# A change to a kernel

A Trainium2 kernel in raw Bass. Each change is traced through the code before it is run; then its result is given, and at the end why.

## The inputs

From the reference program:

~~~python
kernel_name = 'mk_decoder_postln_d2_seqx_r4_49c775'
~~~

The reference program's inputs, by name, type and shape:

~~~text
x: float32 [16, 128, 256]
ctx_1024: float32 [16, 128, 256]
L0_attn_w1_w: float32 [256, 256]
L0_attn_w1_b: float32 [256]
L0_attn_v1_w: float32 [256, 256]
L0_attn_v1_b: float32 [256]
L0_attn_w2_w: float32 [256, 256]
L0_attn_w2_b: float32 [256]
L0_attn_conv_w: float32 [256, 1, 3]
L0_attn_A: float32 [256, 16]
L0_attn_B_ssm: float32 [256, 16]
L0_attn_C_ssm: float32 [256, 16]
L0_attn_D_ssm: float32 [256]
L0_xattn_Wq: float32 [256, 256]
L0_xattn_Wk: float32 [256, 256]
L0_xattn_Wv: float32 [256, 256]
L0_xattn_Wo: float32 [256, 256]
L0_xattn_bo: float32 [256]
L0_ffn_Wr: float32 [256, 16]
L0_ffn_br: float32 [16]
L0_ffn_W1: float32 [16, 256, 1024]
L0_ffn_b1: float32 [16, 1024]
L0_ffn_W2: float32 [16, 1024, 256]
L0_ffn_b2: float32 [16, 256]
L1_attn_ln1_g: float32 [256]
L1_attn_ln1_b: float32 [256]
L1_attn_Wk: float32 [256, 256]
L1_attn_Wv: float32 [256, 256]
L1_attn_Wr: float32 [256, 256]
L1_attn_Wo: float32 [256, 256]
L1_attn_time_decay: float32 [256]
L1_attn_time_first: float32 [256]
L1_attn_mix_k: float32 [256]
L1_attn_mix_v: float32 [256]
L1_attn_mix_r: float32 [256]
L1_attn_ln2_g: float32 [256]
L1_attn_ln2_b: float32 [256]
L1_attn_Wfk: float32 [256, 1024]
L1_attn_Wfv: float32 [1024, 256]
L1_attn_Wfr: float32 [256, 256]
L1_xattn_gamma_x: float32 [256]
L1_xattn_beta_x: float32 [256]
L1_xattn_gamma_l: float32 [256]
L1_xattn_beta_l: float32 [256]
L1_xattn_Wq: float32 [256, 512]
L1_xattn_Wkv: float32 [256, 1024]
L1_xattn_Wo: float32 [512, 256]
L1_ffn_gate_weight: float32 [32, 256]
L1_ffn_gate_bias: float32 [32]
L1_ffn_w_gate: float32 [32, 256, 128]
L1_ffn_w_up: float32 [32, 256, 128]
L1_ffn_w_down: float32 [32, 128, 256]
L1_ffn_shared_w_gate: float32 [256, 128]
L1_ffn_shared_w_up: float32 [256, 128]
L1_ffn_shared_w_down: float32 [128, 256]
L1_ffn_anchor_w_gate: float32 [16, 256, 64]
L1_ffn_anchor_w_up: float32 [16, 256, 64]
L1_ffn_anchor_w_down: float32 [16, 64, 256]
~~~

## The kernel

This version passes the check below. Parts that the changes do not touch are left out, as marked.

~~~python
from collections import deque
from contextlib import ExitStack
import numpy as np
import concourse.bass as bass
from concourse import mybir
ALU = mybir.AluOpType
ACT = mybir.ActivationFunctionType
AX = mybir.AxisListType
F32 = mybir.dt.float32
F16 = mybir.dt.float16
I32 = mybir.dt.int32
U32 = mybir.dt.uint32
NBT = 16
UNITS = ((0, 4), (4, 4), (8, 3), (11, 2), (13, 2), (15, 1))
ROOMS = (0, 0, 0, 1, 0, 2)
D = 256
EPS = 1e-5
NT0 = 47
NT1 = 127
NTA = 32
ROW0 = 2048 + 2048 + 8
ROW1 = 256 + 256 + 256
ROWX = 258
YS = 128 * (NT1 + NTA)
ROWA = 128 + 128 + 256
PIECES = ((("w1", 256), ("v1", 256), ("w2", 256)),
          (("q0", 256), ("k0", 256), ("v0", 256), ("o0", 256)),
          (("k1", 256), ("v1r", 256), ("r1", 256), ("o1", 256), ("fr", 256), ("fk", 1024)),
          (("q2", 512), ("kv2", 1024)),
          (("r0", 16), ("sg", 128), ("su", 128), ("gw", 32)))
WCOLS = {}
WIDTH = []
for _i, _piece in enumerate(PIECES):
    _at = 0
    for _n, _w in _piece:
        WCOLS[_n] = (_i, _at, _w)
        _at += _w
    WIDTH.append(_at)
VEC = ["w1_b", "v1_b", "cw0", "cw1", "cw2", "Dss", "g1", "b1", "td", "tf", "mk", "mv", "mr", "g2", "b2",
       "gx", "bx", "gl", "bl"]
CST = {}
_at = 0
# ... lines 43 to 46 left out
NC = _at
ROWS = ["w2_b", "bo", "br", "gb"]
class Engine:
    def __init__(self, sem, chained):
        self.q, self.sem, self.n, self.seen, self.chained = [], sem, 0, {}, chained
    def wait(self, *handles):
        for sem, value in handles:
            if self.seen.get(id(sem), 0) < value:
                self.seen[id(sem)] = value
                self.q.append((sem, value))
    def __call__(self, fn, *a, w=(), sig=True, free=False, **kw):
        self.wait(*w)
        if self.chained and self.n and not free:
            self.wait((self.sem, self.n))
        if sig:
            self.n += 1
            self.q.append((fn, a, kw, self.sem, 1))
        else:
            self.q.append((fn, a, kw, None, 0))
        return (self.sem, self.n)
    def dma(self, fn, out, in_, lane, w=(), **kw):
        self.wait(*w)
        if lane.n:
            self.wait((lane.sem, lane.n))
        lane.n += 16
        self.q.append((fn, (out, in_), kw, lane.sem, 16))
        return (lane.sem, lane.n)
    def gather(self, fn, out, src, idx, lane, w=()):
        self.wait(*w)
        if lane.n:
            self.wait((lane.sem, lane.n))
        lane.n += 16
        self.q.append((fn, (out, None, src, bass.IndirectOffsetOnAxis(ap=idx, axis=0)), {}, lane.sem, 16))
        return (lane.sem, lane.n)
    def scatter(self, fn, dst, idx, src, lane, w=()):
        self.wait(*w)
        if lane.n:
            self.wait((lane.sem, lane.n))
        lane.n += 16
        self.q.append((fn, (dst, bass.IndirectOffsetOnAxis(ap=idx, axis=0), src, None), {}, lane.sem, 16))
        return (lane.sem, lane.n)
    def dma_at(self, index, most, size, out, src, lane, w=()):
        self.wait(*w)
        if lane.n:
            self.wait((lane.sem, lane.n))
        lane.n += 16
        def run(eng):
            at = eng.value_load(index, min_val=0, max_val=most)
            eng.dma_start(out, src[bass.ds(at * size, size), :]).then_inc(lane.sem, 16)
        self.q.append((run,))
        return (lane.sem, lane.n)
    def copy_at(self, index, most, size, out, src, w=()):
        self.wait(*w)
        self.n += 1
        def run(eng):
            at = eng.value_load(index, min_val=0, max_val=most)
            eng.tensor_copy(out, src[:, bass.ds(at * size, size)]).then_inc(self.sem, 1)
        self.q.append((run,))
        return (self.sem, self.n)
    def emit(self, eng):
        for item in self.q:
            if len(item) == 1:
                item[0](eng)
            elif len(item) == 2:
                eng.wait_ge(item[0], item[1])
            else:
                fn, a, kw, sem, n = item
                ins = fn(*a, **kw)
                if n:
                    ins.then_inc(sem, n)
class Lane:
    def __init__(self, sem):
        self.sem, self.n = sem, 0
class Slots:
    def __init__(self, items):
        self.q = deque((i, ()) for i in items)
    def get(self):
        return self.q.popleft()
    def put(self, item, *handles):
        self.q.append((item, handles))
def pipeline(items, every=1):
    live, items, n = [], deque(items), 0
    while items or live:
        if items and n % every == 0:
            live.append(items.popleft())
        live = [g for g in live if next(g, "end") != "end"]
        n += 1
def build(nc, ins, out):
    with ExitStack() as ctx:
        nsem = [0]
        def sem():
            nsem[0] += 1
            return ctx.enter_context(nc.semaphore(f"s{nsem[0]}"))
        T = Engine(sem(), False)
        V = Engine(sem(), True)
        A = Engine(sem(), False)
        G = Engine(sem(), True)
        S = Engine(sem(), False)
        v, a, p, t, s = nc.vector, nc.scalar, nc.gpsimd, nc.tensor, nc.sync
        arena = ctx.enter_context(nc.sbuf_tensor("arena", [128, 53200], F32))
        top, limit = [0], [53200]
        banks = [ctx.enter_context(nc.psum_tensor(f"bank{i}", [128, 512], F32)) for i in range(8)]
        def alloc(n):
            at = top[0]
            top[0] += (n + 15) // 16 * 16
            assert top[0] <= limit[0], top[0]
            return arena[:, at:at + n]
        def view(ap, off, dims, p0=0, p1=128):
            base = ap[p0:p1, off:off + 1]
            return bass.AP(tensor=base.tensor, offset=base.offset, ap=[list(base.ap[0])] + [list(d) for d in dims])
        def barrier():
            marks = [(e.sem, e.n) for e in (T, V, A, G)]
            for e in (T, V, A, G, S):
                e.wait(*marks)
        def mm(o, l, r, start, stop, w=(), sig=False):
            return T(t.matmul, o, l, r, start=start, stop=stop, w=w, sig=sig, skip_group_check=True)
        def tr(o, i, idn, w=(), sig=False):
            return T(t.transpose, o, i, idn, w=w, sig=sig)
        def sbc(e, n):
            return e[:, n:n + 1]
        X = alloc(16 * D)
        XT = alloc(2 * 2048)
        vec = alloc(2 * len(VEC))
        cst = alloc(NC)
        rows = alloc(D * len(ROWS))
        abc = alloc(96)
        wo2_at = top[0]
        wo2 = alloc(4 * D)
        wfv = alloc(8 * D)
        wsd = alloc(D)
        b2r = alloc(D)
        stats = Slots([alloc(48) for _ in range(6)])
        W, marks = [None] * 5, [0] * 6
        for i in (4, 3, 2, 1, 0):
            marks[i + 1] = top[0]
            W[i] = alloc(2 * WIDTH[i])
        marks[0] = top[0]
        def wcol(name, kc, c0=0, n=None):
            i, at, width = WCOLS[name]
            n = width if n is None else n
            return W[i][:, kc * WIDTH[i] + at + c0:kc * WIDTH[i] + at + c0 + n]
        def vcol(name, kc):
            i = 2 * VEC.index(name) + kc
            return vec[:, i:i + 1]
        def cc(name, i=0, n=None):
            at, width = CST[name]
            return cst[:, at + i:at + i + (width - i if n is None else n)]
        def row(name, dims, n=0):
            return view(rows, D * ROWS.index(name) + n, dims)
        ident = cc("ident")
        xv = ins["x"].rearrange("(g b t) f -> g t b f", g=4, b=4)
        cv = ins["ctx"].rearrange("(g b t) f -> g t b f", g=4, b=4)
        def load_w(i):
            return S.dma(s.dma_start, view(W[i], 0, [[WIDTH[i], 2], [1, WIDTH[i]]]), ins[f"w{i}"].rearrange("(k p) n -> p k n", p=128), Lane(sem()))
        h_abc = S.dma(s.dma_start, abc[:, 0:96], ins["abc"], Lane(sem()))
        h_vec = S.dma(s.dma_start, vec[:, 0:2 * len(VEC)], ins["vec"], Lane(sem()))
        h_cst = S.dma(s.dma_start, cst, ins["cst"], Lane(sem()))
        h_x, h_w = [], [None] * 5
        for g in range(4):
            h_x.append(S.dma(s.dma_start, view(X, g * 1024, [[256, 4], [1, 256]]), xv[g], Lane(sem())))
            if g == 0:
                h_w[0] = load_w(0)
        h_rows = S.dma(s.dma_start, rows, ins["rows"], Lane(sem()))
        for e in (T, V, A, G):
            e.wait(h_cst)
        ps = Slots(range(8))
        def bank(i):
            return banks[i][:, :]
# ... lines 215 to 231 left out
        def to_feature(src, w, nb=4, nk=2):
            got = []
            for kc in range(nk):
                bk, bw = ps.get()
                T.wait(*w, *bw)
                for b in range(nb):
                    h = tr(bank(bk)[:, b * 128:(b + 1) * 128], src(b, kc), ident, sig=(b == nb - 1))
                got.append((kc, bk, h))
            return got
        top[0] = marks[0]
        P = alloc(4096)
        tmpA = alloc(32)
        K = alloc(2 * 256)
# ... lines 245 to 250 left out
        kd = nc.dram_tensor("kd", [256, 256], F32, kind="Internal").ap()
# ... lines 252 to 276 left out
        def load_toeplitz(q):
            tb, tw = mP.get()
            src = bass.AP(tensor=kd.tensor, offset=q * 16 * 256, ap=[[1, 128], [256, 16], [1, 128]])
            return tb, S.dma(s.dma_start, view(tb, 0, [[128, 16], [1, 128]]), src, lanes[q % 5], w=[h_kd, *tw])
        toeplitz = deque(load_toeplitz(q) for q in range(5))
        def phase_a(g):
# ... lines 283 to 331 left out
            yield
        pipeline([phase_a(g) for g in range(4)])
        T.wait(*h_xc.values(), h_pad)
        ssm_h = []
        turned = cy
        def state_space(q):
# ... lines 338 to 359 left out
            yield
        pipeline([state_space(q) for q in range(16)])
        for i in (1, 4, 2):
            h_w[i] = load_w(i)
        h_late = [S.dma(s.dma_start, view(wo2, 0, [[256, 4], [1, 256]]), ins["wo2"].rearrange("(k p) n -> p k n", p=128), Lane(sem())),
                  S.dma(s.dma_start, view(wfv, 0, [[256, 8], [1, 256]]), ins["wfv"].rearrange("(k p) n -> p k n", p=128), Lane(sem())),
                  S.dma(s.dma_start, wsd, ins["wsd"], Lane(sem())),
                  S.dma(s.dma_start, b2r[0:16, :], ins["b2"], Lane(sem()))]
        h_w[3] = load_w(3)
        zt = Slots([P[:, i * 1024:(i + 1) * 1024] for i in range(2)])
        h_x1 = {}
        def phase_b(g):
# ... lines 372 to 388 left out
                ps.put(bk, hv)
            zt.put(z, h)
            yield
            h_x1[g] = yield from layernorm(lambda b: X[:, g * 1024 + b * 256:g * 1024 + b * 256 + 256], lambda b: X[:, g * 1024 + b * 256:g * 1024 + b * 256 + 256], 4)
            yield
        pipeline([phase_b(g) for g in range(4)])
        barrier()
        top[0] = 50912
        mx, posi0, held = alloc(128), alloc(32), alloc(2048)
        yg = Slots([held[:, i * 256:(i + 1) * 256] for i in range(8)])
        lg, pr, mi, idf, sm1 = (held[:, at:at + n] for at, n in ((0, 256), (256, 256), (512, 128), (640, 32), (672, 64)))
        OH = held[:, 736:992].bitcast(F16)
        xd0 = nc.dram_tensor("xd0", [2048, 256], F32, kind="Internal").ap()
        h_xd = []
        top[0], limit[0] = marks[1], 50912
        none = alloc(1462)
        V(v.memset, none, 0.0, free=True)
        xs1 = nc.dram_tensor("xs1", [(32 * 17 + 1) * 128, ROWX], F32, kind="Internal").ap()
        xsa = nc.dram_tensor("xsa", [(16 * 17 + 1) * 128, ROWX], F32, kind="Internal").ap()
        ys1 = nc.dram_tensor("ys1", [YS + 7 * 2048, 256], F32, kind="Internal").ap()
        fills = deque([(xsa, 2176 * e, 2176) for e in range(16)] + [(xs1, 2176 * e, 2176) for e in range(32)] + [(xsa, 16 * 2176, 128), (xs1, 32 * 2176, 128)])
        fl = [Lane(sem()) for _ in range(3)]
        h_fill = []
        def fill_zeros(src, width, w):
            if fills:
                dst, at, n = fills.popleft()
                k = n // 128 * ROWX // width
                to = bass.AP(tensor=dst.tensor, offset=at * ROWX, ap=[[k * width, 128], [width, k], [1, width]])
                h_fill.append(S.dma(s.dma_start, to, view(src, 0, [[0, k], [1, width]]), fl[len(h_fill) % 3], w=[w]))
        ctxb = Slots([alloc(1024) for _ in range(2)])
        cT = Slots([alloc(1024) for _ in range(2)])
        qm = Slots([alloc(2048) for _ in range(2)])
        kT = Slots([alloc(1024) for _ in range(2)])
        Vb = Slots([alloc(4 * 512) for _ in range(2)])
        oT = Slots([alloc(1024) for _ in range(2)])
        pe = Slots([alloc(512) for _ in range(8)])
        mq = Slots([alloc(128) for _ in range(3)])
        mT = Slots([alloc(128) for _ in range(2)])
        rc = Slots([alloc(256) for _ in range(2)])
        sel = alloc(576)
        h_sel = S.dma(s.dma_start, sel, ins["sel"], Lane(sem()))
        clane = [Lane(sem()) for _ in range(2)]
        for i in range(2):
            vb, _ = Vb.get()
# ... lines 433 to 438 left out
        def softmax_block(bk, h, nh, nk, m, mo):
            V(v.tensor_reduce, m[:, mo:mo + nh], view(bank(bk), 0, [[nk, nh], [1, nk]]), AX.X, ALU.max, w=[h], free=True)
            b1, bw = sb.get()
            h = V(v.tensor_tensor, view(b1, 0, [[nk, nh], [1, nk]]), view(bank(bk), 0, [[nk, nh], [1, nk]]), view(m, mo, [[1, nh], [0, nk]]), ALU.subtract, w=bw)
            ps.put(bk, h)
            yield
            h = A(a.activation, b1, b1, ACT.Exp, w=[h])
            return b1, h
        def turn_block(b1, h):
            bk, bw = ps.get()
            T.wait(h, *bw)
            for j in range(4):
                h = tr(bank(bk)[:, j * 128:(j + 1) * 128], b1[:, j * 128:(j + 1) * 128], ident, sig=(j == 3))
            sb.put(b1, h)
            b2, bw = pt.get()
            h = A(a.activation, b2, bank(bk), ACT.Copy, w=[h, *bw])
            ps.put(bk, h)
            return b2, h
        C = [dict() for _ in range(4)]
        def xrow(g):
            return lambda b: X[:, (4 * g + b) * 256:(4 * g + b) * 256 + 256]
        def load_c(g):
            cb, cw = ctxb.get()
            C[g]["ctx"] = cb, S.dma(s.dma_start, view(cb, 0, [[256, 4], [1, 256]]), cv[g], clane[g % 2], w=cw)
        def pre_c(g):
            c = C[g]
# ... lines 465 to 513 left out
        def parts(g, b):
            q, k = C[g]["q"], C[g]["k"]
            keys = [[k[32 * r:32 * r + 32, m * 512 + b * 128:m * 512 + b * 128 + 128] for r in range(4)] for m in range(2)]
            ques = [[q[32 * r:32 * r + 32, j * 512 + b * 128:j * 512 + b * 128 + 128] for r in range(4)] for j in range(4)]
            return keys, ques
        def four():
            got = [ps.get() for _ in range(4)]
            for _, bw in got:
                T.wait(*bw)
            return [i for i, _ in got]
# ... lines 524 to 538 left out
        def turned_max(m, hm):
            bk, bw = ps.get()
            h = tr(bank(bk)[:, 0:128], m, ident, w=[hm, *bw], sig=True)
            mq.put(m, h)
            mt, w = mT.get()
            hm = A(a.activation, mt, bank(bk)[:, 0:128], ACT.Copy, w=[h, *w])
            ps.put(bk, hm)
            return mt, hm
# ... lines 547 to 592 left out
        def logits(c0, nb, name, E, hx):
            for kc, bk, h in to_feature(lambda b, kc: X[:, (c0 + b) * 256 + kc * 128:(c0 + b) * 256 + kc * 128 + 128], [hx], nb):
                h = A(a.activation, XT[:, kc * 2048 + c0 * 128:kc * 2048 + (c0 + nb) * 128], bank(bk)[:, 0:128 * nb], ACT.Copy, w=[h])
                ps.put(bk, h)
            yield
            bk, bw = ps.get()
            T.wait(h, *bw)
            for b in range(nb):
                c = c0 + b
                for kc in range(2):
                    h = mm(bank(bk)[:, b * E:b * E + E], XT[:, kc * 2048 + c * 128:kc * 2048 + c * 128 + 128], wcol(name, kc), kc == 0, kc == 1, sig=(b == nb - 1 and kc == 1))
            return bk, h
        def choose_c(g):
            h_xd.append(S.dma(s.dma_start, xd0[512 * g:512 * g + 512, :].rearrange("(c p) f -> p c f", p=128), view(X, g * 1024, [[256, 4], [1, 256]]), Lane(sem()), w=[h_x1[g]]))
            T.wait(h_w[4])
            bk, h = yield from logits(4 * g, 4, "r0", 16, h_x1[g])
            l3, p3 = view(lg, 64 * g, [[16, 4], [1, 16]]), view(pr, 64 * g, [[16, 4], [1, 16]])
            h = V(v.tensor_tensor, l3, view(bank(bk), 0, [[16, 4], [1, 16]]), row("br", [[0, 4], [1, 16]]), ALU.add, w=[h, h_rows])
# ... lines 611 to 620 left out
            for fn, d in ((v.max, None), (v.max_index, mi.bitcast(U32))):
                for c in range(4 * g, 4 * g + 4):
                    if d is None:
                        V(fn, mx[:, 8 * c:8 * c + 8], pr[:, 16 * c:16 * c + 16], free=c > 4 * g)
                    else:
                        V(fn, d[:, 8 * c:8 * c + 8], mx[:, 8 * c:8 * c + 8], pr[:, 16 * c:16 * c + 16], free=c > 4 * g)
            V(v.tensor_copy, view(idf, 8 * g, [[2, 4], [1, 2]]), view(mi.bitcast(U32), 32 * g, [[8, 4], [1, 2]]))
            C[g]["oh"] = V(v.tensor_tensor, view(OH, 128 * g, [[16, 8], [1, 16]]), view(idf, 8 * g, [[1, 8], [0, 16]]), view(cc("iota"), 0, [[0, 8], [1, 16]]), ALU.is_equal)
        def post_c(g):
# ... lines 630 to 632 left out
            for b2 in range(2):
# ... lines 634 to 643 left out
                yield
            h_x1[g] = yield from layernorm(xrow(g), xrow(g), 4)
            yield
            yield from choose_c(g)
            yield
        def nothing():
            yield
        for g in range(2):
            load_c(g)
        for _ in pre_c(0):
            pass
        pre, post, es, slot = None, None, None, [0]
        def fill():
            if post:
                next(post, None)
            if pre and slot[0] % 3 != 2:
                next(pre, None)
            slot[0] += 1
        for n in range(16):
            g, b = n // 4, n % 4
            if b == 0:
                for _ in pre or ():
                    pass
                pre, slot[0] = (pre_c(g + 1) if g < 3 else None), 0
            m, hm = maxima(g, b)
            if n:
                values((n - 1) // 4, (n - 1) % 4, es)
            fill()
            if n and b == 0:
                for _ in post or ():
                    pass
                post = post_c(g - 1)
            for _ in range(1 + n % 2):
                fill_zeros(none, 1462, hm)
            mt, hm = turned_max(m, hm)
            fill()
            es = powers(g, b, mt, hm)
            fill()
        values(3, 3, es)
        for _ in post:
            pass
        for _ in post_c(3):
            pass
        barrier()
        top[0] = marks[2]
        tri16 = alloc(64).bitcast(F16)
        ones16 = alloc(64).bitcast(F16)
        def route(E, KK, NT, OH, oh_h, keep, spare, big, o):
            for n, sz in (("posi", 16 * KK), ("exp", NT), ("gidx", NT)):
                o[n] = o[n] if n in o else keep(sz)
            first = spare(48 * E)
            o["ex"], o["cs"], o["t16"] = (first[:, i * 16 * E:(i + 1) * 16 * E] for i in range(3))
            for n, sz in (("ti", E), ("te", E),
                          ("pos", 16 * KK), ("hl", 16 * KK), ("cmp", NT), ("iok", 64 * KK)):
                o[n] = spare(sz)
            iok = o["iok"].bitcast(F16)
            V(v.tensor_copy, tri16, cc("tri"))
            V(v.tensor_copy, ones16, cc("ones"), free=True)
            hm = V(v.tensor_copy, view(iok, 0, [[KK, 128], [1, KK]]), view(cc("iota"), 0, [[1, 128], [0, KK]]), free=True)
            b1, w1 = ps.get()
            b2, w2 = ps.get()
            T.wait(hm, oh_h, *w1, *w2)
            for lhs, bk in ((ones16, b2), (tri16, b1)):
                for kk in range(KK):
                    h = mm(bank(bk)[:, 0:16 * E], lhs, view(OH, kk * E, [[KK * E, 16], [1, E]]), kk == 0, kk == KK - 1, sig=True)
                if bk == b2:
                    h2 = h
            yield
            ec = [[16, E], [1, 16]]
            V(v.tensor_copy, view(o["cs"], 0, ec), view(bank(b2), 0, [[1, E], [E, 16]]), w=[h2])
# ... lines 714 to 718 left out
            V(v.tensor_reduce, o["ti"], view(o["t16"], 0, ec), AX.X, ALU.add)
            h1 = V(v.tensor_tensor_scan, o["te"], cc("ones", 0, E), o["ti"], 0.0, ALU.mult, ALU.add)
            yield
            b3, w3 = ps.get()
            h3 = tr(bank(b3)[0:E, 0:128], o["te"], ident, w=[h1, *w3], sig=True)
            V(v.tensor_tensor, o["ti"], o["te"], o["ti"], ALU.subtract)
            ex3 = view(o["ex"], 0, [[1, 16], [16, E]])
            V(v.scalar_tensor_tensor, ex3, view(o["ti"], 0, [[0, 16], [1, E]]), 128.0, ex3, ALU.mult, ALU.add)
            hb = V(v.tensor_tensor, ex3, view(bank(b1), 0, [[E, 16], [1, E]]), ex3, ALU.add, w=[h])
            ps.put(b1, hb)
            ps.put(b2, hb)
            h3 = V(v.tensor_scalar, o["cmp"][0:E, :], cc("iota", 0, NT)[0:E, :], bank(b3)[0:E, 0:1], None, ALU.is_ge, w=[h3])
            h3 = mm(bank(b3)[:, 128:128 + NT], cc("ones")[0:E, :], o["cmp"][0:E, :], True, True, w=[h3], sig=True)
            yield
            V(v.tensor_tensor, view(big, 0, [[KK * E, 16], [E, KK], [1, E]]), view(OH, 0, [[KK * E, 16], [E, KK], [1, E]]), view(o["ex"], 0, [[1, 16], [0, KK], [16, E]]), ALU.mult)
            yield
            V(v.tensor_reduce, o["pos"], view(big, 0, [[E, 16 * KK], [1, E]]), AX.X, ALU.add)
            yield
            pi, ti, hl = o["posi"].bitcast(I32), o["pos"].bitcast(I32), o["hl"].bitcast(F16)
            n = 16 * KK
            V(v.tensor_copy, pi, o["pos"])
            V(v.tensor_scalar, ti, pi, 7, None, ALU.logical_shift_right)
            V(v.tensor_copy, hl[:, 0:n], ti)
            V(v.tensor_scalar, ti, pi, 127, None, ALU.bitwise_and)
            V(v.tensor_copy, hl[:, n:2 * n], ti)
            o["hexp"] = V(v.tensor_scalar, o["exp"].bitcast(I32), bank(b3)[:, 128:128 + NT], float(E - 1), None, ALU.min, w=[h3])
            ps.put(b3, o["hexp"])
            yield
            n_in = min(3, 48 * E // (128 * KK))
            bufs = Slots([first[:, i * 128 * KK:(i + 1) * 128 * KK] for i in range(n_in)] + [spare(128 * KK) for _ in range(3 - n_in)])
            bk, bw = ps.get()
            T.wait(*bw)
            todo = None
            def products(c, b, lo, hi, h, h0):
                T.wait(h, h0)
                for kk in range(KK):
                    h = mm(bank(bk)[:, 0:NT], view(lo, kk, [[KK, 128]]), view(hi, kk, [[KK, NT]]), c == 0 and kk == 0, c == 15 and kk == KK - 1, sig=True)
                bufs.put(b, h)
                return h
            for c in range(16):
                if todo:
                    products(*todo)
                b, w = bufs.get()
                lo, hi = b.bitcast(F16)[:, 0:128 * KK], b.bitcast(F16)[:, 128 * KK:(128 + NT) * KK]
                h = V(v.tensor_tensor, view(hi, 0, [[KK, NT], [1, KK]]), view(iok, 0, [[KK, NT], [1, KK]]), view(hl, c * KK, [[0, NT], [1, KK]]), ALU.is_equal, w=w, free=c > 0)
                h0 = V(v.tensor_tensor, view(lo, 0, [[KK, 128], [1, KK]]), view(iok, 0, [[KK, 128], [1, KK]]), view(hl, n + c * KK, [[0, 128], [1, KK]]), ALU.is_equal, free=True)
                h = A(a.activation, hi, hi, ACT.Copy, scale=cc("tok", c, 1), w=[h])
                todo = (c, b, lo, hi, h, h0)
                yield
            h = products(*todo)
            o["h"] = V(v.tensor_copy, o["gidx"].bitcast(I32), bank(bk)[:, 0:NT], w=[h], free=True)
            ps.put(bk, o["h"])
            yield
        ys0 = nc.dram_tensor("ys0", [NT0 * 128, 256], F32, kind="Internal").ap()
        Gm = alloc(256)
        GT = XT[:, 0:2048]
        h = C[3]["oh"]
        r = {"posi": posi0}
        r["big"] = alloc(512)
        for _ in route(16, 2, NT0, OH, h, alloc, alloc, r["big"], r):
            pass
        V(v.tensor_tensor, view(r["big"], 0, [[32, 16], [16, 2], [1, 16]]), view(OH, 0, [[32, 16], [16, 2], [1, 16]]), view(mx, 0, [[8, 16], [1, 2], [0, 16]]), ALU.mult)
        hg = V(v.tensor_reduce, Gm.rearrange("p (c e) -> p c e", c=16), view(r["big"], 0, [[32, 16], [1, 16], [16, 2]]), AX.X, ALU.add)
        for g in range(4):
            bk, bw = ps.get()
            T.wait(hg, *bw)
            for b in range(4):
                h = tr(bank(bk)[0:16, b * 128:(b + 1) * 128], Gm[:, (4 * g + b) * 16:(4 * g + b) * 16 + 16], ident, sig=(b == 3))
            h_gt = V(v.tensor_copy, GT[0:16, g * 512:(g + 1) * 512], bank(bk)[0:16, :], w=[h], free=True)
            ps.put(bk, h_gt)
        wring = Slots([alloc(ROW0) for _ in range(5)])
        xring = Slots([alloc(256) for _ in range(5)])
        xtr = Slots([alloc(256) for _ in range(2)])
        hr = Slots([XT[:, 2048:3072], XT[:, 3072:4096], alloc(1024)])
        yr = Slots([alloc(256) for _ in range(3)])
        wl = [Lane(sem()) for _ in range(8)]
        xl = [Lane(sem()) for _ in range(8)]
        yl = [Lane(sem()) for _ in range(3)]
        G.wait(r["h"], *h_xd)
        S.wait(r["hexp"])
        exps, gidx = r["exp"].bitcast(I32), r["gidx"].bitcast(I32)
        wbank = ins["bank0"]
        h_ys, first = [], []
        def tile0(i):
            wt, ww = wring.get()
            hw = S.dma_at(exps[0:1, i:i + 1], 15, 128, wt, wbank, wl[i % 5], w=[*ww, *first[i - 1:i]])
            xt_, xw = xring.get()
            hx = G.gather(p.indirect_dma_start, xt_, xd0, gidx[:, i:i + 1], xl[i % 5], w=xw)
            if i < 4:
                first.append(hx)
            yield
            yield
            bk, bw = ps.get()
            T.wait(hx, *bw)
            for j in range(2):
                h = tr(bank(bk)[:, j * 128:(j + 1) * 128], xt_[:, j * 128:(j + 1) * 128], ident, sig=(j == 1))
            xring.put(xt_, h)
            xt2, xw = xtr.get()
            h = V(v.tensor_copy, xt2, bank(bk)[:, 0:256], w=[h, *xw], free=True)
            ps.put(bk, h)
            yield
            T.wait(h, hw)
            hb, hbw = hr.get()
            for mg in range(2):
                bk, bw = ps.get()
                T.wait(*bw)
                hs = []
                for m in range(4):
                    mm_ = 4 * mg + m
                    for j in range(2):
                        h = mm(bank(bk)[:, m * 128:(m + 1) * 128], wt[:, 1024 * j + 128 * mm_:1024 * j + 128 * mm_ + 128], xt2[:, j * 128:(j + 1) * 128], j == 0, j == 1, sig=(m == 3 and j == 1))
                for m in range(4):
                    mm_ = 4 * mg + m
                    o_, i_ = hb[:, mm_ * 128:(mm_ + 1) * 128], bank(bk)[:, m * 128:(m + 1) * 128]
                    if mg:
                        hh = V(v.tensor_scalar, o_, i_, sbc(wt, 4096 + mm_), 0.0, ALU.add, ALU.max, w=[h, *hbw], free=True)
                    else:
                        hh = A(a.activation, o_, i_, ACT.Relu, bias=sbc(wt, 4096 + mm_), w=[h, *hbw])
                if mg:
                    h1 = hh
                else:
                    h0 = hh
                ps.put(bk, hh)
            xtr.put(xt2, h)
            yield
            yield
            bk, bw = ps.get()
            T.wait(h0, h1, *bw)
            for m in range(8):
                h = mm(bank(bk)[:, 0:256], hb[:, m * 128:(m + 1) * 128], wt[:, 2048 + m * 256:2048 + m * 256 + 256], m == 0, m == 7, sig=(m == 7))
            wring.put(wt, h)
            hr.put(hb, h)
            yb, yw = yr.get()
            h = A(a.activation, yb, bank(bk)[:, 0:256], ACT.Copy, w=[h, *yw])
            ps.put(bk, h)
            h = S.dma(s.dma_start, ys0[i * 128:(i + 1) * 128, :], yb, yl[i % 3], w=[h])
            yr.put(yb, h)
            h_ys.append(h)
            yield
        pipeline([tile0(i) for i in range(NT0)])
        for e in (T, V, A, G):
            e.wait(*h_ys[-3:])
        G.wait(*h_ys)
        barrier()
        cl = [Lane(sem()) for _ in range(8)]
        posi = posi0.bitcast(I32)
        def comb0(g):
            got = {}
            for b in range(4):
                c = 4 * g + b
                for kk in range(2):
                    buf, w = yg.get()
                    got[b, kk] = (buf, G.gather(p.indirect_dma_start, buf, ys0, posi[:, 2 * c + kk:2 * c + kk + 1], cl[2 * b + kk], w=w))
                if b == 1:
                    yield
            yield
            hx = []
            for b2 in range(2):
                bk, bw = ps.get()
                T.wait(h_gt, *bw, *h_late)
                for b in range(2):
                    c = 4 * g + 2 * b2 + b
                    h = mm(bank(bk)[:, b * 256:(b + 1) * 256], GT[0:16, c * 128:(c + 1) * 128], b2r[0:16, :], True, True, sig=(b == 1))
                xx = X[:, g * 1024 + b2 * 512:g * 1024 + b2 * 512 + 512]
# ... lines 883 to 891 left out
            yield
            yield from layernorm(xrow(g), xrow(g), 4)
        top[0] = marks[2]
        dec = alloc(1024)
        sm2 = alloc(32)
        xnb = Slots([alloc(1024) for _ in range(2)])
        XN = Slots([alloc(2 * 516) for _ in range(2)])
# ... lines 899 to 906 left out
        XI = Slots([alloc(1024) for _ in range(2)])
        kk_ = Slots([alloc(4096)])
        rl = Slots([alloc(512) for _ in range(3)])
        th = Slots([alloc(512) for _ in range(2)])
        none = alloc(ROWX)
        V(v.memset, none, 0.0, free=True)
        tdc = [vec[:, 2 * VEC.index("td"):2 * VEC.index("td") + 2]]
        h = A(a.activation, sm2[:, 0:2], tdc[0], ACT.Exp)
# ... lines 915 to 919 left out
        for _ in range(2):
# ... lines 921 to 923 left out
        def affine(src, hs, gn, bn):
            xn, xw = XN.get()
            for kc, bk, h in to_feature(src, [hs]):
                hn = V(v.tensor_scalar, view(xn, 516 * kc + 1, [[129, 4], [1, 128]]), view(bank(bk), 0, [[128, 4], [1, 128]]), vcol(gn, kc), vcol(bn, kc), ALU.mult, ALU.add, w=[h, *xw], free=True)
                ps.put(bk, hn)
            return xn, hn, h
        def phase_e(g):
            xg = lambda b: X[:, (4 * g + b) * 256:(4 * g + b) * 256 + 256]
            yield from comb0(g)
            xb, xw = xnb.get()
            h = yield from layernorm(xg, lambda b: xb[:, b * 256:(b + 1) * 256], 4, w=xw)
            fill_zeros(none, ROWX, (V.sem, V.n))
            yield
            fill_zeros(none, ROWX, (T.sem, T.n))
            xn, hn, h = affine(lambda b, kc: xb[:, b * 256 + kc * 128:b * 256 + kc * 128 + 128], h, "g1", "b1")
            xnb.put(xb, h)
            mixed = []
# ... lines 941 to 1070 left out
        pipeline([phase_e(g) for g in range(4)], every=2)
# ... lines 1072 to 1074 left out
        XB = Slots([alloc(6 * ROWX) for _ in range(2)])
        wd = alloc(224)
        h_wd = S.dma(s.dma_start, wd, ins["wd"], Lane(sem()))
        def chooser(nb):
            got = [alloc(n * nb) for n in (32, 32, 32, 4, 16, 16, 4, 8, 8, 6)] + [alloc(96 * nb).bitcast(F16), alloc(8 * nb).bitcast(F16)]
            return got + [alloc(192 * nb), alloc(32), alloc(nb), alloc(32 * nb), alloc(16 * nb), alloc(7 * nb)]
# ... lines 1081 to 1095 left out
        LT = Slots([alloc(2048) for _ in range(2)])
# ... lines 1097 to 1106 left out
        F = [dict() for _ in range(4)]
        FB = [dict() for _ in range(16)]
# ... lines 1109 to 1186 left out
        def half_f(g, b, hf):
# ... lines 1188 to 1222 left out
            for e, hn in es:
                bk, bw = ps.get()
                T.wait(hn, *bw)
                for i in range(4):
                    h = tr(bank(bk)[:, i * 128:(i + 1) * 128], e[:, i * 128:(i + 1) * 128], ident, sig=(i == 3))
# ... lines 1228 to 1332 left out
        def place(c0, nb, hx, hp, ht):
# ... lines 1334 to 1339 left out
            hc = A(a.activation, view(b, 256, [[ROWX, nb], [1, 2]]), view(wd, 14 * c0 + 12, [[14, nb], [1, 2]]), ACT.Copy, w=[h_wd])
            hs = [G.scatter(p.indirect_dma_start, xsa, at[:, 6 * nb + c:6 * nb + c + 1], b[:, ROWX * c:ROWX * c + ROWX], sl[c], w=[hc, hp]) for c in range(nb)]
            h_sa.extend(hs)
            XB.put(b, *hs)
            yield
            for c in range(nb):
# ... lines 1346 to 1349 left out
                for kk in range(6):
                    hs.append(G.scatter(p.indirect_dma_start, xs1, at[:, 6 * c + kk:6 * c + kk + 1], b[:, ROWX * kk:ROWX * kk + ROWX], sl[kk], w=[hc, hp]))
                    if kk % 2:
                        yield
# ... lines 1354 to 1371 left out
        def post_f(g, b):
# ... lines 1373 to 1382 left out
            yield
            h = yield from layernorm(lambda _b: xg, lambda _b: xg, 1)
            yield
            for u, (c0, nb) in enumerate(UNITS):
                if c0 + nb == 4 * g + b + 1:
                    yield from choose_f(u, c0, nb, h)
                    yield
        items = [pre_f(0)] + [nothing() for _ in range(7)] + [keys_f(0, 0)] + [nothing() for _ in range(6)]
        last = None
        for g in range(4):
            for b in range(4):
                blocks = [half_f(g, b, 0), half_f(g, b, 1)]
                n = 4 * g + b + 1
                blocks.insert(0, keys_f(n // 4, n % 4) if n < 16 else nothing())
                blocks.insert(2, post_f(*last) if last else nothing())
                if b == 0 and g < 3:
                    blocks.insert(2, pre_f(g + 1))
                items += blocks
                last = (g, b)
        WB = arena[:, marks[4]:marks[4] + 32 * ROW1]
        h_wb, r1 = [], {}
        def load_experts():
            i = len(h_wb)
            h_wb.append(S.dma(s.dma_start, view(WB, 4 * i * ROW1, [[ROW1, 4], [1, ROW1]]), ins["bank1"][512 * i:512 * (i + 1), :].rearrange("(e p) n -> p e n", p=128), Lane(sem()), w=[r1["h"]] if i >= 4 else ()))
        def early():
            yield
            S.wait((T.sem, T.n), (V.sem, V.n), (A.sem, A.n), (G.sem, G.n))
            for i in range(4):
                load_experts()
        pipeline(items + [nothing() for _ in range(3)] + [early(), post_f(*last)] + [nothing() for _ in range(5)] + [shared(g) for g in range(4)])
        for _ in placing[-1]:
            pass
        barrier()
        limit[0] = 45216
        top[0] = marks[4] + 32 * ROW1
        old = arena[:, wo2_at:wo2_at + 3072]
        aring = Slots([old[:, i * ROWA:(i + 1) * ROWA] for i in range(6)] + [spare])
        yr = Slots([alloc(256) for _ in range(4)])
        xring = Slots([alloc(ROWX) for _ in range(6)])
        wbufs = [alloc(ROW1) for _ in range(3)]
        aring.put(wbufs[2][:, 0:ROWA])
        xt4 = Slots(range(2))
        xtr = Slots([rooms[0][12][:, i * 256:(i + 1) * 256] for i in range(3)])
        hr = Slots([rooms[0][0], rooms[0][1]])
        twd = alloc(2 * (NTA + NT1))
        def tables(E, NT, run, o):
            cnt, t16, ti, te = alloc(E), sh1[:, 0:16 * E], alloc(E), alloc(E)
            o["exp"], o["blk"] = alloc(NT), alloc(NT)
            V(v.scalar_tensor_tensor, cnt, cc("iota", 0, E), -2176.0, run, ALU.mult, ALU.add)
            V(v.tensor_tensor, view(t16, 0, [[16, E], [1, 16]]), view(cnt, 0, [[1, E], [0, 16]]), view(cc("iota128"), 0, [[0, E], [1, 16]]), ALU.is_gt)
            V(v.tensor_reduce, ti, view(t16, 0, [[16, E], [1, 16]]), AX.X, ALU.add)
            h = V(v.tensor_tensor_scan, te, cc("ones", 0, E), ti, 0.0, ALU.mult, ALU.add)
            yield
            bk, bw = ps.get()
            T.wait(h, *bw)
            tr(bank(bk)[0:E, 0:128], te, ident)
            h = tr(bank(bk)[0:E, 128:256], ti, ident, sig=True)
            tT, cmp_ = sh2[0:E, 0:256], sh2[0:E, 256:256 + NT]
            h = V(v.tensor_copy, tT, bank(bk)[0:E, 0:256], w=[h])
            ps.put(bk, h)
            h = V(v.tensor_scalar, cmp_, cc("iota", 0, NT)[0:E, :], tT[:, 0:1], None, ALU.is_ge)
            yield
            bk, bw = ps.get()
            T.wait(h, *bw)
            mm(bank(bk)[:, 0:NT], cc("ones")[0:E, :], cmp_, True, True)
            h = mm(bank(bk)[:, 128:128 + NT], tT[:, 128:256], cmp_, True, True, sig=True)
            j = sh3[:, 0:NT]
            V(v.tensor_tensor, j, cc("iota", 0, NT), bank(bk)[:, 128:128 + NT], ALU.subtract, w=[h])
            V(v.tensor_scalar, o["exp"].bitcast(I32), bank(bk)[:, 0:NT], float(E - 1), None, ALU.min, free=True)
            h = V(v.scalar_tensor_tensor, j, bank(bk)[:, 0:NT], 17.0, j, ALU.mult, ALU.add)
            ps.put(bk, h)
            o["h"] = V(v.tensor_scalar, o["blk"].bitcast(I32), j, 17.0 * E, None, ALU.min)
            yield
        sh1, sh2, sh3 = (WB[:, 24576 - 512 * (i + 1):24576 - 512 * i] for i in range(3))
        ra = {}
        h_y = []
        xl1, yl1 = [Lane(sem()) for _ in range(6)], [Lane(sem()) for _ in range(4)]
        def scale_row(n, xt_, hx):
            tw = twd[:, 2 * n:2 * n + 2]
            V(v.tensor_copy, tw[:, 0:1], xt_[:, 256:257], w=[hx], free=True)
            return tw, V(v.scalar_tensor_tensor, tw.bitcast(I32)[:, 1:2], cc("part"), 128.0 * n, xt_[:, 257:258], ALU.add, ALU.max, free=True)
        def send(n, tw, yb, h, hd):
            h = G.scatter(p.indirect_dma_start, ys1, tw.bitcast(I32)[:, 1:2], yb, yl1[n % 4], w=[h, hd])
            yr.put(yb, h)
            h_y.append(h)
        def anchors(i):
            exps, blks = ra["exp"].bitcast(I32), ra["blk"].bitcast(I32)
            two = (2 * i, 2 * i + 1)
            xs = []
            for n in two:
                xt_, xw = xring.get()
                xs.append((xt_, S.dma_at(blks[0:1, n:n + 1], 17 * 16, 128, xt_[:, 0:ROWX], xsa, xl1[n % 6], w=[ra["h"], *xw])))
            yield
            ws = []
            for n in two:
                wt, ww = aring.get()
                E = S if n % 4 == 3 else A
                ws.append((wt, E.dma_at(exps[0:1, n:n + 1], 15, 128, wt[:, 0:ROWA], ins["banka"], wl[n % 8], w=[ra["h"], *ww])))
            if i % 2 and len(h_wb) < 8:
                load_experts()
            yield
# ... lines 1484 to 1489 left out
            tws = []
            for n, (xt_, hx) in zip(two, xs):
                tws.append(scale_row(n, xt_, hx))
                xring.put(xt_, h, tws[-1][1])
# ... lines 1494 to 1518 left out
            for k, n in enumerate(two):
                tw, hd = tws[k]
                yb, yw = yr.get()
                if k:
                    h = V(v.tensor_scalar, yb, bank(got[k][0])[:, 0:256], tw[:, 0:1], None, ALU.mult, w=[hs[k], hd, *yw], free=True)
                else:
                    h = A(a.activation, yb, bank(got[k][0])[:, 0:256], ACT.Copy, scale=tw[:, 0:1], w=[hs[k], hd, *yw])
                ps.put(got[k][0], h)
                send(n, tw, yb, h, hd)
            yield
        def tile1(i, n):
            exps, blks = r1["exp"].bitcast(I32), r1["blk"].bitcast(I32)
            xt_, xw = xring.get()
            hx = S.dma_at(blks[0:1, i:i + 1], 17 * 32, 128, xt_[:, 0:ROWX], xs1, xl1[n % 6], w=[r1["h"], *xw])
            yield
            yield
            bk, bw = ps.get()
            T.wait(hx, *bw)
            for j in range(2):
                h = tr(bank(bk)[:, j * 128:(j + 1) * 128], xt_[:, j * 128:(j + 1) * 128], ident, sig=(j == 1))
            tw, hd = scale_row(n, xt_, hx)
            xring.put(xt_, h, hd)
            xt2, xw = xtr.get()
            h = A(a.activation, xt2, bank(bk)[:, 0:256], ACT.Copy, w=[h, *xw])
            ps.put(bk, h)
            yield
            wt, ww = wring.get()
            hw = V.copy_at(exps[0:1, i:i + 1], 31, ROW1, wt, WB, w=[*ww, *h_wb])
            yield
            bk, bw = ps.get()
            T.wait(h, hw, *bw)
            for u in range(2):
                for j in range(2):
                    h = mm(bank(bk)[:, u * 128:(u + 1) * 128], wt[:, (2 * u + j) * 128:(2 * u + j) * 128 + 128], xt2[:, j * 128:(j + 1) * 128], j == 0, j == 1, sig=(u == 1 and j == 1))
            xtr.put(xt2, h)
            hb, hbw = hr.get()
            h = A(a.activation, hb, bank(bk)[:, 0:128], ACT.Silu, w=[h, *hbw])
            yield
            h = V(v.tensor_tensor, hb, bank(bk)[:, 128:256], hb, ALU.mult, w=[h], free=True)
            ps.put(bk, h)
            yield
            bk, bw = ps.get()
            h = mm(bank(bk)[:, 0:256], hb, wt[:, 512:768], True, True, w=[h, *bw], sig=True)
            wring.put(wt, h)
            hr.put(hb, h)
            yb, yw = yr.get()
            h = A(a.activation, yb, bank(bk)[:, 0:256], ACT.Copy, scale=tw[:, 0:1], w=[h, hd, *yw])
            ps.put(bk, h)
            send(n, tw, yb, h, hd)
            yield
        for _ in tables(16, NTA, runa, ra):
            pass
        S.wait(*h_sa)
        items = [tables(32, NT1, run1, r1)]
        pipeline(items + [anchors(i) for i in range(NTA // 2)])
        assert len(h_sh) == 4 and len(h_wb) == 8
        S.wait(*h_s1)
        V.wait(r1["h"])
        wring = Slots([])
        for _ in range(2):
            n4, w = xt4.get()
            wring.put(wbufs[n4], *w)
        wring.put(wbufs[2], *[h for _, w in aring.q for h in w])
        for b, w in (XB.get(), XB.get()):
            for i in range(2):
                wring.put(b[:, i * ROW1:(i + 1) * ROW1], *w)
        pipeline([tile1(i, NTA + i) for i in range(NT1)])
        S.wait(*h_y)
        S.wait((V.sem, V.n))
        yg = Slots([WB[:, i * 1792:(i + 1) * 1792] for i in range(6)])
        acc = Slots([xtr.get()[0] for i in range(3)])
        cl = [Lane(sem()) for _ in range(6)]
        ol = [Lane(sem()) for _ in range(3)]
        h_out = []
        def comb1(c):
            b, w = yg.get()
            hb = S.dma(s.dma_start, b, ys1[YS + 896 * c:YS + 896 * (c + 1), :].rearrange("(p k) f -> p (k f)", k=7), cl[c % 6], w=w)
            yield
            yield
            yield
            yield
            xx = X[:, c * 256:(c + 1) * 256]
            ht = G(p.tensor_tensor, b[:, 1536:1792], b[:, 1280:1536], b[:, 1536:1792], ALU.add, w=[hb])
            bk, bw = ps.get()
            T.wait(hb, h_sh[c // 4], *h_late, *bw)
            mm(bank(bk)[:, 0:256], ident, xx, True, False)
            mm(bank(bk)[:, 0:256], XT[:, c * 128:(c + 1) * 128], wsd, False, False)
            for kk in range(5):
# ... lines 1607 to 1611 left out
            ac, aw = acc.get()
            h = yield from layernorm(lambda b: xx, lambda b: ac, 1, w=[hx, *aw])
            h = S.dma(s.dma_start, out[c * 128:(c + 1) * 128, :], ac, ol[c % 3], w=[h])
            acc.put(ac, h)
            h_out.append(h)
            yield
        pipeline([comb1(c) for c in range(16)])
        S.wait(*h_out)
        block = ctx.enter_context(nc.Block())
        @block.sync
        def _(e):
            S.emit(e)
        @block.tensor
        def _(e):
            T.emit(e)
        @block.vector
        def _(e):
            V.emit(e)
        @block.scalar
        def _(e):
            A.emit(e)
        @block.gpsimd
        def _(e):
            G.emit(e)
def constants():
    c = np.zeros((128, NC), np.float32)
    def put(name, val):
        at, w = CST[name]
        c[:, at:at + w] = val
    r = np.arange(128)
    put("ident", np.eye(128))
# ... lines 1643 to 1658 left out
def destinations():
    r = np.arange(128)
    wd = np.zeros((128, 16, 7, 2), np.float32)
    wd[:, :, 6, 0] = 0.1
    wd[:, :, :, 1] = YS + 896 * np.arange(16)[None, :, None] + 7 * r[:, None, None] + np.arange(7)[None, None, :]
    return wd.reshape(128, 224)
def selectors():
    r = np.arange(128)
    lines = (r[:, None] % 32 == np.arange(4)[None, :])[:, :, None].repeat(128, 2).reshape(128, 512)
    halves = np.broadcast_to(np.arange(32)[None, :] < 16, (128, 32))
    return np.concatenate([lines, halves, ~halves], 1).astype(np.float32)
def kernel(**inputs):
    import concourse.bacc as bacc
    from concourse.bass_utils import run_bass_kernel_spmd as run
    I = {k: np.asarray(x) for k, x in inputs.items()}
    cat = lambda xs: np.ascontiguousarray(np.concatenate(xs, 1))
# ... lines 1675 to 1703 left out
    ins = {k: nc.dram_tensor(f"in_{k}", x.shape, mybir.dt.from_np(x.dtype), kind="ExternalInput").ap() for k, x in arrays.items()}
    out = nc.dram_tensor("out_x", (2048, 256), F32, kind="ExternalOutput").ap()
# ... lines 1706 to 1709 left out
~~~

## The check

Each version is built for the chip and then run in the instruction-level simulator with its race detector on. The run must end, and the outputs must be finite and agree with the reference within bounds. A version can fail by a data race, a semaphore race, a deadlock, NaN or inf, wrong values, a read of memory that it has not written, or a refusal by the build. The simulator fills memory that was never written with NaN and refuses most reads of bytes that still belong to an earlier tile.

## Change 1, to the kernel above

~~~diff
--- before.py
+++ after.py
@@ -1,5 +1,5 @@
 from collections import deque
-from contextlib import ExitStack
+from contextlib import ExitStack, contextmanager
 import numpy as np
 import concourse.bass as bass
 from concourse import mybir
@@ -18,6 +18,8 @@
 NT0 = 47
 NT1 = 127
 NTA = 32
+LIKELY0 = 41
+LIKELY1 = 114
 ROW0 = 2048 + 2048 + 8
 ROW1 = 256 + 256 + 256
 ROWX = 258
@@ -103,12 +105,22 @@
             eng.tensor_copy(out, src[:, bass.ds(at * size, size)]).then_inc(self.sem, 1)
         self.q.append((run,))
         return (self.sem, self.n)
-    def emit(self, eng):
-        for item in self.q:
+    def emit(self, eng, q=None):
+        for item in self.q if q is None else q:
             if len(item) == 1:
                 item[0](eng)
             elif len(item) == 2:
                 eng.wait_ge(item[0], item[1])
+            elif len(item) == 6:
+                count, least, most, body, had, gets = item
+                at = eng.value_load(count, min_val=0, max_val=most)
+                with eng.If(at > least):
+                    self.emit(eng, body)
+                with eng.Else():
+                    if gets:
+                        if had:
+                            eng.wait_ge(self.sem, had)
+                        eng.sem_inc(self.sem, gets)
             else:
                 fn, a, kw, sem, n = item
                 ins = fn(*a, **kw)
@@ -162,6 +174,18 @@
             return T(t.matmul, o, l, r, start=start, stop=stop, w=w, sig=sig, skip_group_check=True)
         def tr(o, i, idn, w=(), sig=False):
             return T(t.transpose, o, i, idn, w=w, sig=sig)
+        @contextmanager
+        def where_more(count, least, most, h):
+            engines = (T, V, A, G, S)
+            outer = []
+            for e in engines:
+                e.wait(h)
+                outer.append((e.q, e.n, dict(e.seen)))
+                e.q = []
+            yield
+            for e, (q, n, seen) in zip(engines, outer):
+                q.append((count, least, most, e.q, n, e.n - n))
+                e.q, e.seen = q, seen
         def sbc(e, n):
             return e[:, n:n + 1]
         X = alloc(16 * D)
@@ -175,6 +199,7 @@
         wfv = alloc(8 * D)
         wsd = alloc(D)
         b2r = alloc(D)
+        counts = alloc(2).bitcast(I32)
         stats = Slots([alloc(48) for _ in range(6)])
         W, marks = [None] * 5, [0] * 6
         for i in (4, 3, 2, 1, 0):
@@ -407,6 +432,8 @@
         xsa = nc.dram_tensor("xsa", [(16 * 17 + 1) * 128, ROWX], F32, kind="Internal").ap()
         ys1 = nc.dram_tensor("ys1", [YS + 7 * 2048, 256], F32, kind="Internal").ap()
         fills = deque([(xsa, 2176 * e, 2176) for e in range(16)] + [(xs1, 2176 * e, 2176) for e in range(32)] + [(xsa, 16 * 2176, 128), (xs1, 32 * 2176, 128)])
+        ys0 = nc.dram_tensor("ys0", [NT0 * 128, 256], F32, kind="Internal").ap()
+        h_tail = S.dma(s.dma_start, ys0[LIKELY0 * 128:, :].rearrange("(p k) f -> p (k f)", p=128), view(none, 0, [[0, NT0 - LIKELY0], [1, 256]]), Lane(sem()), w=[(V.sem, V.n)])
         fl = [Lane(sem()) for _ in range(3)]
         h_fill = []
         def fill_zeros(src, width, w):
@@ -766,10 +793,10 @@
                 todo = (c, b, lo, hi, h, h0)
                 yield
             h = products(*todo)
+            o["hn"] = V(v.tensor_copy, counts[:, 0:1], o["te"][:, E - 1:E])
             o["h"] = V(v.tensor_copy, o["gidx"].bitcast(I32), bank(bk)[:, 0:NT], w=[h], free=True)
             ps.put(bk, o["h"])
             yield
-        ys0 = nc.dram_tensor("ys0", [NT0 * 128, 256], F32, kind="Internal").ap()
         Gm = alloc(256)
         GT = XT[:, 0:2048]
         h = C[3]["oh"]
@@ -855,10 +882,19 @@
             yr.put(yb, h)
             h_ys.append(h)
             yield
-        pipeline([tile0(i) for i in range(NT0)])
+        pipeline([tile0(i) for i in range(LIKELY0)])
+        with where_more(counts[0:1, 0:1], LIKELY0, NT0, r["hn"]):
+            kept = wl
+            wl, xl, yl = ([Lane(sem()) for _ in range(n)] for n in (5, 5, 3))
+            S.wait(h_tail)
+            pipeline([tile0(i) for i in range(LIKELY0, NT0)])
+            V.wait(*h_ys[LIKELY0:])
+            V(v.memset, r["exp"][:, 0:1], 0.0)
+        wl = kept
+        del h_ys[LIKELY0:]
         for e in (T, V, A, G):
             e.wait(*h_ys[-3:])
-        G.wait(*h_ys)
+        G.wait(h_tail, *h_ys)
         barrier()
         cl = [Lane(sem()) for _ in range(8)]
         posi = posi0.bitcast(I32)
@@ -1432,6 +1468,7 @@
             V(v.tensor_tensor, view(t16, 0, [[16, E], [1, 16]]), view(cnt, 0, [[1, E], [0, 16]]), view(cc("iota128"), 0, [[0, E], [1, 16]]), ALU.is_gt)
             V(v.tensor_reduce, ti, view(t16, 0, [[16, E], [1, 16]]), AX.X, ALU.add)
             h = V(v.tensor_tensor_scan, te, cc("ones", 0, E), ti, 0.0, ALU.mult, ALU.add)
+            o["hn"] = V(v.tensor_copy, counts[:, 1:2], te[:, E - 1:E])
             yield
             bk, bw = ps.get()
             T.wait(h, *bw)
@@ -1582,7 +1619,15 @@
         for b, w in (XB.get(), XB.get()):
             for i in range(2):
                 wring.put(b[:, i * ROW1:(i + 1) * ROW1], *w)
-        pipeline([tile1(i, NTA + i) for i in range(NT1)])
+        pipeline([tile1(i, NTA + i) for i in range(LIKELY1)])
+        known = len(h_y)
+        with where_more(counts[0:1, 1:2], LIKELY1, NT1, r1["hn"]):
+            xl1, yl1 = [Lane(sem()) for _ in range(6)], [Lane(sem()) for _ in range(4)]
+            pipeline([tile1(i, NTA + i) for i in range(LIKELY1, NT1)])
+            V.wait(*h_y[known:])
+            V(v.memset, r1["exp"][:, 0:1], 0.0)
+        del h_y[known:]
+        barrier()
         S.wait(*h_y)
         S.wait((V.sem, V.n))
         yg = Slots([WB[:, i * 1792:(i + 1) * 1792] for i in range(6)])
~~~

### Trace

1. The hunks, in order.
- The imports gain `contextmanager`.
- New constants: `LIKELY0 = 41`, `LIKELY1 = 114`.
- `emit` takes a queue and handles 6-tuples: load a count, `If` runs a body, `Else` waits and bumps the engine's own semaphore.
- `where_more` captures the five queues.
- `counts = alloc(2)` shifts later arena addresses by 16 words.
- `ys0` is declared earlier. `h_tail` zeroes its rows 41*128 onward from `none`.
- `route` writes `counts[:, 0:1]` and sets `o["hn"]`.
- `tile0` is split 41 + 6, with new lanes for the 6. `G.wait` gains `h_tail`.
- `tables` writes `counts[:, 1:2]` for both calls.
- `tile1` is split 114 + 13, with new lanes, then `barrier()`.

2. `emit` dispatch. Existing items have length 1 (`run`), 2 (a wait) and 5 (an instruction). A 6-tuple `(count, least, most, e.q, n, e.n - n)` collides with none of them and unpacks in the same order as `count, least, most, body, had, gets`.

3. Capture. `outer.append((e.q, e.n, dict(e.seen)))` copies `seen`, and the body then mutates the live one. Does a wait met only inside the body hide a later necessary wait? `e.q, e.seen = q, seen` restores the copy, so later code re-emits its waits. `e.n` is left advanced, which the else path has to match.

4. Else path arithmetic. Say V has 900 signals at entry and the body adds 60. Else does `wait_ge(V.sem, 900)` then `sem_inc(V.sem, 60)`, giving 960, which equals `V.n`. Could the bump overtake instructions still in flight? The wait on `had` precedes it, so all earlier signalled work has finished. S never calls `__call__`, so had = gets = 0 and nothing is emitted. G in these bodies only uses `gather` or `scatter`, which bump lanes, so gets = 0 too. Branch agreement between engines holds because all five read one word.

5. Lane semaphores. DMA increments in an untaken body never happen, so any outer wait on them would hang. For tile0 the body binds `wl, xl, yl` to new lanes; `tile0` is a closure over build's names and sees them. Its indices are `wl[i % 5]`, `xl[i % 5]`, `yl[i % 3]`, and sizes 5, 5, 3 fit. Afterwards `wl = kept` restores eight for `wl[n % 8]` in `anchors`. `del h_ys[LIKELY0:]` removes body handles before `e.wait(*h_ys[-3:])`. Slots put back with lane handles inside the body: only `yr.put(yb, h)`, and `yr` is rebound later. `ps.put` carries V or A handles, which the else path satisfies. `wring`, `xring` and `xtr` carry T handles.

6. The taken body for tile0. First trip i = 41: `first[40:41]` is empty, since `first` holds 4; the ring handles come from outer tiles. Middle trip i = 44 reuses `yl[2]`, which had its first use at i = 41, so its own lane wait is inside the body. Last trip i = 46 writes rows 5888 to 6015, the end of `ys0`. Who orders these writes against `comb0`'s gathers, once the handles are deleted? `V.wait(*h_ys[LIKELY0:])` then a signalled memset, then `barrier()` makes G wait on V's count. The writes also follow the zeroing through `S.wait(h_tail)`.

7. The memset on `r["exp"][:, 0:1]`: does it race S's `value_load` of tile 0? That load precedes tile 0's DMA and everything that led to the body's stores, all waited by V. No conflict.

8. Count production. `o["te"]` is the inclusive scan of tiles per expert, so column E-1 is the total. In `route`, `te` has its own `spare(E)` and the `bufs` slices come from `first` (768 words, three of 256), so it is intact at the copy. The copy is chained on V, fp32 to I32. Maxima: 4096/128 + 15 = 47 and 12288/128 + 31 = 127, equal to `most`. Tables for `ra` writes column 1 too, before `r1`: the former generator is exhausted before the latter starts, and both are on V, so column 1 finally holds the 32-expert count.

9. Zeroing `ys0`. Destination: 768 rows, per partition 6*256 = 1536 elements; source view 6 repeats of 256, also 1536. The destination is two-dimensional and the source three-dimensional; elsewhere the printed DMAs match dimension by dimension. Does the build refuse this? The Trainium skill does not say, and element counts agree, so it stays a risk, not a finding. A repeating source is legal.

10. Lifetime of `none`. It is at `marks[1]` = `marks[2]` + 2048 words. The route stage takes 64+64+256+512+48+48+768+16+16+32+32+48+128 = 2032 words, so `wring` slot 0 covers `none` and tile0(0) writes it by DMA with no wait on `h_tail`. Is the zeroing's read of `none` finished? The loop issues 24 fills on three lanes after it, so S itself waits for fills 0 to 20. All of these spread over 128 partitions. The Trainium skill's DMA page says a semaphore increment lands only after every earlier write from that SDMA engine, across its queues. Each such full count of 16 therefore implies that the earlier `h_tail` has written, and so read, everything.

11. Writer of `none` before the read: the memset precedes, and `w=[(V.sem, V.n)]` names it. The barrier ahead frees the region from the earlier phase.

12. tile1 split. `known` is 32 + 114 = 146. Body trips i = 114..126 use n = 146..158; `twd` has 318 words, and 2*158+1 = 317 fits. New `xl1` (6) and `yl1` (4) match the moduli. `copy_at` advances V's count and is inside the body list. Body scatters into `ys1` are waited by V, a memset follows, then `barrier()` makes S wait on V before `comb1` reads. `del h_y[known:]` keeps `S.wait(*h_y)` on outer lanes.

13. Skipped tiles. Would `comb1` miss rows? Tiles at or past the count hold only padding, whose destination is row 128*n + part, below `YS`, while `comb1` reads from `YS` on. For `ys0`, valid positions lie below count*128, and the skipped tiles' rows are zeroed anyway.

14. Reuse afterwards. `acc` takes `xtr` buffers without handles; the new barrier orders T before V there. `yg` over `WB` is written by S after `S.wait((V.sem, V.n))`, which on the else path is reached only after `had`.

15. Space and semaphores: 16 words more, and 26 semaphores more. The hidden allocations prevent a total; growth is small. `counts` is outside `old`, which spans only `wo2` and `wfv`.

16. Weighing. No printed line gives a certain fault. The riskiest new access is the untaken body's bookkeeping, closed by `eng.sem_inc(self.sem, gets)` after `wait_ge(self.sem, had)`, together with the deleted lane handles. Residual risks are the builder's view of the unlike DMA shapes and of a count load and branch on the tensor queue. The forecast is that the version passes.

Verdict before the run: it passes the check (chance of passing: 70 in 100).

### Result

The version passed the check. It also gave the right result on a Trainium2 chip.

## Why change 1 passed

A near version failed with a data race:

~~~text
RaceCondition: Single-core race (core 0)
WRITE(arena) without proper synchronization with prior op READ(arena) which is Pool_sequencer instruction #171, but this WRITE is only synchronized with Pool_sequencer instructions through #170.
Prior Instruction I-22652 :  PL TensorLoad out=[R[Pool_tmp_load_arena_22651]] in=[dt.int32@arena_set+23248:[[53200, 1], [1, 1]]] 
Current Instruction I-13632 : DVE Memset wait:S[s2]>=701 out=[dt.float32@arena_set+22256:[[53200, 128], [1, 1024]]] mode=Const constant=0  update:S[s2]++1
~~~

From that version to this one (the hunks that bear on the fault; 4 others are left out):

~~~diff
--- before.py
+++ after.py
@@ -200,4 +200,5 @@
         wsd = alloc(D)
         b2r = alloc(D)
+        counts = alloc(2).bitcast(I32)
         stats = Slots([alloc(48) for _ in range(6)])
         W, marks = [None] * 5, [0] * 6
@@ -714,5 +717,5 @@
         ones16 = alloc(64).bitcast(F16)
         def route(E, KK, NT, OH, oh_h, keep, spare, big, o):
-            for n, sz in (("posi", 16 * KK), ("exp", NT), ("gidx", NT), ("n", 1)):
+            for n, sz in (("posi", 16 * KK), ("exp", NT), ("gidx", NT)):
                 o[n] = o[n] if n in o else keep(sz)
             first = spare(48 * E)
@@ -791,9 +794,8 @@
                 yield
             h = products(*todo)
-            o["hn"] = V(v.tensor_copy, o["n"].bitcast(I32), o["te"][:, E - 1:E])
+            o["hn"] = V(v.tensor_copy, counts[:, 0:1], o["te"][:, E - 1:E])
             o["h"] = V(v.tensor_copy, o["gidx"].bitcast(I32), bank(bk)[:, 0:NT], w=[h], free=True)
             ps.put(bk, o["h"])
             yield
-        ys0 = nc.dram_tensor("ys0", [NT0 * 128, 256], F32, kind="Internal").ap()
         Gm = alloc(256)
         GT = XT[:, 0:2048]
@@ -882,7 +884,8 @@
             yield
         pipeline([tile0(i) for i in range(LIKELY0)])
-        with where_more(r["n"].bitcast(I32)[0:1, 0:1], LIKELY0, NT0, r["hn"]):
+        with where_more(counts[0:1, 0:1], LIKELY0, NT0, r["hn"]):
             kept = wl
             wl, xl, yl = ([Lane(sem()) for _ in range(n)] for n in (5, 5, 3))
+            S.wait(h_tail)
             pipeline([tile0(i) for i in range(LIKELY0, NT0)])
             V.wait(*h_ys[LIKELY0:])
~~~

The easiest place to break is the count's address. In `emit` every engine runs `eng.value_load(count, ...)`, and that load increments no semaphore. For G `gets` is 0, because the bodies give G only gathers or scatters, so its else path emits nothing. `barrier()` waits on `(e.sem, e.n)` marks and therefore cannot cover Pool's load.

The near version kept the count in `o["n"]`, taken from the route scratch. From `marks[2]` the words are 64 + 64 + 256 + 512 + 48 + 48 = 992, so the count sat at offset 992. The message gives 23248 − 22256 = 992, so the memset starts at `marks[2]`. It is 1024 wide, which fits `dec = alloc(1024)`, the first buffer after `top[0] = marks[2]`. The memset's own line is left out, so naming `dec` is likely rather than printed. It covers the count, and the message says it is ordered with Pool only through #170, while the load is #171.

Here `counts = alloc(2).bitcast(I32)` lies below the `marks`, after `b2r` and outside `old`, and no printed line allocates it again. Column 0 is written once, by `route`, before the loads. Column 1 is written only by the two `tables` calls, both before `tile1`. The deciding rule comes from the code and the message: a load that signals nothing, and whose engine sends no later signal that the rewriting engine waits for, needs bytes that are not reused.

The trace in hindsight. The forecast was right, but the decisive risk was passed over. Step 8 settled who writes the counts, and step 15 only noted `counts` lies outside `old`. No step asked when Pool's load of the count finishes, or what later overwrites its bytes. Step 7 asked that for `r["exp"]` and S alone.

Step 15 is false in "26 semaphores more": 1 for `h_tail`, 5 + 5 + 3 for `tile0` and 6 + 4 for `tile1` make 24.

The pass settles step 9's doubt over the unlike DMA shapes and step 16's over the branch on the tensor queue. Step 15 gave no space total, because allocations are left out.

To carry over. When a change makes an engine load a branch count from memory and that load increments no semaphore, check that the count's bytes are not in scratch that a later phase rewrites behind a barrier of engine counts.
